# A change to a kernel

A Trainium2 kernel in raw Bass. Each change is traced through the code before it is run; then its result is given, and at the end why.

## The inputs

From the reference program:

~~~python
kernel_name = 'mk_adaln_d1_jaxref_r8_dc4506'
_drawn_inputs = setup_inputs
def setup_inputs(seed: int=0):
    np.random.seed(seed)
    _w = jnp.asarray
    def _L0_attn_setup():
        import jax, jax.numpy as jnp
        import numpy as np
        HEADS = 16
        KV_HEADS = 4
        DIM_HEAD = 128
        DIM = 256
        ROPE_BASE = 10000.0
        def rotate_half(t):
            t1, t2 = jnp.split(t, 2, axis=-1)
            return jnp.concatenate((-t2, t1), axis=-1)
        def apply_rotary(t, cos, sin):
            return t * cos + rotate_half(t) * sin
        key = jax.random.key(seed)
        ks = jax.random.split(key, 6)
        b, n = (4, 128)
        s = 1.0 / np.sqrt(DIM)
        x = jax.random.normal(ks[0], (b, n, DIM), dtype=jnp.float32)
        Wq = jax.random.normal(ks[1], (DIM, HEADS * DIM_HEAD), dtype=jnp.float32) * s
        Wk = jax.random.normal(ks[2], (DIM, KV_HEADS * DIM_HEAD), dtype=jnp.float32) * s
        Wv = jax.random.normal(ks[3], (DIM, KV_HEADS * DIM_HEAD), dtype=jnp.float32) * s
        Wo = jax.random.normal(ks[4], (HEADS * DIM_HEAD, DIM), dtype=jnp.float32) * s
        head_scale = 1.0 + 0.02 * jax.random.normal(ks[5], (1, HEADS, 1, 1), dtype=jnp.float32)
        return {'x': x, 'Wq': Wq, 'Wk': Wk, 'Wv': Wv, 'Wo': Wo, 'head_scale': head_scale}
    _L0_attn_in = _L0_attn_setup()
    def _L0_ffn_setup():
        import jax, jax.numpy as jnp
        import numpy as np
        TOP_K = 4
        key = jax.random.key(seed)
        ks = jax.random.split(key, 5)
        H, I, E = (256, 96, 32)
        s = 0.02
        return {'hidden_states': jax.random.normal(ks[0], (1, 128, H), jnp.float32), 'router_w': jax.random.normal(ks[1], (E, H), jnp.float32) * s, 'gate_w': jax.random.normal(ks[2], (E, I, H), jnp.float32) * s, 'up_w': jax.random.normal(ks[3], (E, I, H), jnp.float32) * s, 'down_w': jax.random.normal(ks[4], (E, H, I), jnp.float32) * s}
    _L0_ffn_in = _L0_ffn_setup()
    _L0_c = _w((lambda *s: np.random.randn(*s).astype(np.float32) * 0.05)(4, 256))
    _L0_wmod = _w((lambda *s: np.random.randn(*s).astype(np.float32) * 0.05)(256, 6 * 256) * 256 ** (-0.5))
    _d = {'L0_attn_x': _L0_attn_in['x'], 'L0_attn_Wq': _L0_attn_in['Wq'], 'L0_attn_Wk': _L0_attn_in['Wk'], 'L0_attn_Wv': _L0_attn_in['Wv'], 'L0_attn_Wo': _L0_attn_in['Wo'], 'L0_attn_head_scale': _L0_attn_in['head_scale'], 'L0_ffn_router_w': _L0_ffn_in['router_w'], 'L0_ffn_gate_w': _L0_ffn_in['gate_w'], 'L0_ffn_up_w': _L0_ffn_in['up_w'], 'L0_ffn_down_w': _L0_ffn_in['down_w'], 'L0_c': _L0_c, 'L0_wmod': _L0_wmod}
    _x0 = _d['L0_attn_x']
    _d['L0_attn_x'] = jax.random.normal(jax.random.fold_in(jax.random.key(seed), 1), (4, 1024, 256), dtype=_x0.dtype)
    del _x0
    return _d
def setup_inputs(seed=0):
    import zlib
    import numpy as np
    out = dict(_drawn_inputs(seed))
    spreads = {}
    factors = {'L0_attn_head_scale': 8.0,
     'L0_ffn_router_w': 8.0,
     'L0_ffn_gate_w': 8.0,
     'L0_ffn_up_w': 8.0,
     'L0_ffn_down_w': 8.0}
    for name, (base, spread) in spreads.items():
        noise = np.random.default_rng([zlib.crc32(name.encode()), seed]).standard_normal(out[name].shape)
        drawn = base * np.exp(spread * noise) if base else spread * noise
        out[name] = jnp.asarray(drawn.astype(out[name].dtype))
    for name, factor in factors.items():
        out[name] = (out[name] * factor).astype(out[name].dtype)
    return out
~~~

## The kernel

This version passes the check below. Parts that the changes do not touch are left out, as marked.

~~~python
from contextlib import ExitStack
import concourse.bass as bass
from concourse import mybir
ALU = mybir.AluOpType
ACT = mybir.ActivationFunctionType
AX_X = mybir.AxisListType.X
F32 = mybir.dt.float32
F32R = mybir.dt.float32r
BF16 = mybir.dt.bfloat16
U32 = mybir.dt.uint32
P = 128
B, N, D = 4, 1024, 256
H, KV, DH = 16, 4, 128
G = H // KV
T = N // P
KD = D // P
CH = 4
# ... lines 18 to 24 left out
ONE = 1
# ... lines 26 to 33 left out
def tile_order(n):
    nj, proj, unit, order = n % T + 1, projected_in(n), n // CH + 1, []
    before = projected_in(n - 1) if n else []
# ... lines 37 to 66 left out
        for step in tile_order(n):
# ... lines 68 to 86 left out
def attention(nc, x, wq, wk, wv, wo, hscale, c, wmod, cos, sin, ident, causal, rows_dram, modp, wsplit, x1, ident_sb):
    with ExitStack() as ctx:
        def sb(name, shape, dt=F32):
            return ctx.enter_context(nc.sbuf_tensor(name, shape, dt))
        def sem(name):
            return ctx.enter_context(nc.semaphore(name))
# ... lines 93 to 114 left out
        mv = sb("mv", [P, T, 2])
        rstd = sb("rstd", [P, 2, T])
        mhalf = sb("mhalf", [P, T])
        eps = sb("eps", [P, T])
# ... lines 119 to 180 left out
        block = ctx.enter_context(nc.Block())
        @block.sync
        def _(sp):
# ... lines 184 to 225 left out
        def _(pe):
# ... lines 227 to 232 left out
            with pe.Fori(0, B) as b:
# ... lines 234 to 248 left out
                def project(p, unit):
                    kv, c = divmod(unit, T // CH)
                    into = bank("project", p, unit)
# ... lines 252 to 254 left out
                    if p == "V":
                        for t in range(CH):
                            tok = (c * CH + t) * P
# ... lines 258 to 266 left out
                def scores(n, h):
# ... lines 268 to 271 left out
                    tok = (i % CH) * P
# ... lines 273 to 279 left out
                def turn(n, j):
# ... lines 281 to 283 left out
                    into = bank("turn", n, j)
# ... lines 285 to 295 left out
                def project_out(n, half):
                    bank_free("out", n, half)
                    into = bank("out", n, half)
# ... lines 299 to 331 left out
        def _(act):
# ... lines 333 to 401 left out
        def _(dve):
# ... lines 403 to 506 left out
        def _(pool):
# ... lines 508 to 562 left out
def prepare(nc, ctx, sb, sem, wq, wk, wv, wo, hscale, c, wmod, cos, sin, ident, causal, wsplit,
# ... lines 564 to 592 left out
    with block_cm as block:
        @block.sync
        def _(sp):
# ... lines 596 to 631 left out
        def _(act):
            act.wait_ge(mod_loaded, 16 * (KD * B + 1))
            act.activation(c_act[:, 0], c_sb[:], ACT.Exp, scale=-1.0).then_inc(exp_done, 1)
            for n, kv in enumerate(order):
                act.wait_ge(wraw_loaded[kv % 2], 16 * (3 * KD + 1) * (n // 2 + 1))
                if n >= 2:
                    act.wait_ge(wsplit_stored[kv % 2], 16)
                act.copy(wbuf[:, kv % 2, 0, :], wraw[kv % 2]).then_inc(whi_done, 1)
        @block.vector
        def _(dve):
            dve.memset(mhalf[:], -0.5)
            dve.memset(eps[:], EPS).then_inc(mhalf_set, 1)
            dve.wait_ge(exp_done, 1)
            dve.tensor_scalar(c_act[:, 1], c_act[:, 0], 1.0, None, ALU.add).then_inc(silu_steps, 1)
# ... lines 646 to 648 left out
            dve.tensor_tensor(c_act[:, 0], c_act[:, 2], c_sb[:], ALU.mult).then_inc(silu_steps, 1)
# ... lines 650 to 668 left out
            for half, dest in enumerate((ga, gb)):
                src = s_ps[:, half, :]
                dve.wait_ge(gate_filled, half + 1)
                dve.tensor_scalar(signs[0], src, 0.0, 2.0, ALU.is_ge, ALU.mult).then_inc(gate_steps, 1)
                dve.wait_ge(gate_steps, steps + 1)
                dve.tensor_scalar(signs[2], signs[0], -1.0, None, ALU.add).then_inc(gate_steps, 1)
                dve.wait_ge(gate_steps, steps + 2)
                dve.tensor_tensor(signs[1], src, signs[2], ALU.mult).then_inc(gate_steps, 1)
                dve.wait_ge(gate_steps, steps + 3)
                dve.scalar_tensor_tensor(out=dest[:].rearrange("p b d -> p (b d)") if half == 0 else swapped[:].rearrange("p s w -> p (s w)"),
                                         in0=signs[1], scalar=0.25, in1=signs[2],
                                         op0=ALU.max, op1=ALU.mult).then_inc(gate_steps, 1)
# ... lines 681 to 684 left out
            for bb in range(B):
                dve.wait_ge(gate_filled, 3 + bb)
                dve.tensor_copy(shift_row[:, bb, :], rows_ps[bb][:, 0:D]).then_inc(gate_steps, 1)
                dve.tensor_scalar(scale_row[:, bb, :], rows_ps[bb][:, D:2 * D], 1.0, None, ALU.add).then_inc(gate_steps, 1)
            split_low(3)
        @block.gpsimd
        def _(pool):
            pool.wait_ge(const_loaded, 16 * 5)
            pool.tensor_copy(causal_sb[:], causal_f)
            pool.tensor_copy(identb_sb[:], ident_sb[:]).then_inc(mhalf_set, 1)
            pool.wait_ge(mhalf_set, 2)
        @block.tensor
        def _(pe):
            pe.wait_ge(silu_steps, 3)
            pe.wait_ge(mod_loaded, 16 * (KD * B + 1))
            for sec in range(6):
                for half in range(KD):
                    col = (sec * KD + half) * B
                    for k in range(KD):
                        last = pe.matmul(modp_ps[:, col:col + B], wm[:, k, sec * D + half * P:sec * D + (half + 1) * P],
                                         c_act[:, 0, k, :], start=(k == 0), stop=(k == KD - 1))
            last.then_inc(modp_filled, 1)
            pe.wait_ge(wide_done, 1)
            for half, sec in enumerate((2, 5)):
                for bb in range(B):
                    for k in range(KD):
                        last = pe.matmul(s_ps[:, half, bb * D:(bb + 1) * D], c_wide[:, k, bb, :],
                                         wm[:, k, sec * D:(sec + 1) * D], start=(k == 0), stop=(k == KD - 1))
                last.then_inc(gate_filled, 1)
            pe.wait_ge(gate_steps, 1)
            for bb in range(B):
                for k in range(KD):
                    last = pe.matmul(rows_ps[bb][:, :], c_wide[:, k, bb, :], wm[:, k, 3 * D:5 * D], start=(k == 0), stop=(k == KD - 1))
                last.then_inc(gate_filled, 1)
E, TOPK, FI = 32, 4, 96
# ... lines 720 to 725 stand in the diff
    with ExitStack() as ctx:
        def sb(name, shape, dt=F32):
            return ctx.enter_context(nc.sbuf_tensor(name, shape, dt))
        def sem(name):
            return ctx.enter_context(nc.semaphore(name))
        def bank(name, dt=F32):
            return ctx.enter_context(nc.psum_tensor(name, [P, 512], dt))
        banks = [bank(f"bank{i}") for i in range(8)]
        wgu = sb("wgu", [P, KD, E, 2 * FI])
        wd = sb("wd", [P, E, D])
        x_all = sb("x_all", [P, B * T, D])
        w4_all = sb("w4_all", [P, B * T + FU, TOPK])
        hot_all = sb("hot_all", [P, B * T, TOPK, E], BF16)
# ... lines 739 to 745 stand in the diff
        experts(nc, banks, idtab, h2, ydram, wgu, wd, etab, offtab, ident_sb)
        combine(nc, x_all, rows_dram, ydram, out, w4_all, pos_all)
def route_tokens(nc, banks, gw, uw, dw, wgu, wd, x1, x_all, rows_dram, rw, idtab, h2, tri, iota_e, ebase, tokens, ident_sb,
                 w4_all, hot_all, rank_all, totals, iota_m, etab, offtab, pos_all):
    EG = 2
    WFILLS = EG + EG // 2
    with ExitStack() as ctx:
        sb = lambda name, shape, dt=F32: ctx.enter_context(nc.sbuf_tensor(name, shape, dt))
        sem = lambda name: ctx.enter_context(nc.semaphore(name))
        work = sb("work", [P, 3, T * D])
        xb, hb = (work[:, k].rearrange("p (t d) -> p t d", d=D) for k in range(2))
        hbt = work[:, 2].rearrange("p (t k c) -> p t k c", k=KD, c=P)
        mod = sb("mod", [P, 2, D])
        rwr = sb("rwr", [P, D])
        rwt = sb("rwt", [P, KD, E])
        st = sb("st", [P, B * T, 6])
        mv = sb("mv2", [P, B * T, 2])
        rstd = sb("rstd2", [P, 2, B * T])
        mhalf = sb("mhalf2", [P, B * T])
        eps = sb("eps2", [P, B * T])
# ... lines 766 to 769 left out
        at_f = sb("at_f", [P, T, TOPK])
        diff = sb("diff", [P, T, TOPK])
        e4 = sb("e4", [P, T, TOPK])
        esum = sb("esum", [P, 2, T])
        hot = sb("hot", [P, T, TOPK, E])
        mask = sb("mask", [P, T, E], BF16)
        runsum = sb("runsum", [P, E], BF16)
# ... lines 777 to 781 left out
        slot_u = sb("slot_u", [P, T, TOPK], U32)
        tok = sb("tok", [P, B * T], U32)
        tokb = sb("tokb", [P, T], U32)
        tri_sb = sb("tri_sb", [P, P], BF16)
        tri_f = work[:, 2, 0:P]
        ones = sb("ones", [P, P], BF16)
        iota_sb = sb("iota_sb", [P, E])
        ebase_sb = sb("ebase_sb", [P, E])
        M = NSLOT_TILES
# ... lines 791 to 801 left out
        tile_e = sb("tile_e", [P, 3, M])
        packed = sb("packed", [P, PACK - 1, M // PACK])
        off_f = sb("off_f", [P, 4, M])
# ... lines 805 to 807 left out
        graw = sb("graw", [P, 2, 2, EG, D])
        draw = sb("draw", [P, 2, EG, KD, FI])
        raw_loaded = [sem("raw_loaded0"), sem("raw_loaded1")]
        turned = sem("turned")
        weight_copied = sem("weight_copied")
# ... lines 813 to 817 left out
        block = ctx.enter_context(nc.Block())
        @block.sync
        def _(sp):
            sp.dma_start(rwr[0:E, :], rw).then_inc(s["const2"], 16)
            sp.dma_start(tri_f, tri).then_inc(s["const2"], 16)
            sp.dma_start(iota_sb[:], iota_e).then_inc(s["const2"], 16)
            sp.dma_start(ebase_sb[:], ebase).then_inc(s["const2"], 16)
            sp.dma_start(tok[:], tokens).then_inc(s["const2"], 16)
            sp.dma_start(iota_m_sb[:], iota_m).then_inc(s["const2"], 16)
            for b in range(B):
                sp.dma_start(x_all[:, b * T:(b + 1) * T], x1[b:b + 1].rearrange("o (t p) d -> p (o t) d", p=P)).then_inc(x_loaded[b], 16)
            sp.wait_ge(s["zeroed"], 1)
            sp.dma_start(idtab.rearrange("(p n) o -> p (n o)", p=P), zero.bitcast(U32)).then_inc(s["tab_set"], 16)
            sp.sem_inc(s["h2_stored"], ONE)
            def load_weights(g):
                for k, w in enumerate((gw, uw)):
                    sp.dma_start(graw[0:FI, g % 2, k], w[g * EG:(g + 1) * EG].rearrange("e i d -> i e d")).then_inc(raw_loaded[g % 2], 16)
                for e in range(EG):
                    sp.dma_start(draw[:, g % 2, e], dw[g * EG + e].rearrange("(k p) i -> p k i", p=P)).then_inc(raw_loaded[g % 2], 16)
            for g in range(2):
                load_weights(g)
            with sp.Fori(0, B) as b:
                sp.wait_ge(s["h2_stored"], ONE + b * 16)
                for k in range(2):
                    sp.dma_start(mod[:, k, :], rows_dram[k + 1:k + 2, bass.ds(b, 1), :].rearrange("a b d -> a (b d)").broadcast_to([P, D])).then_inc(s["mod_loaded2"], 16)
                sp.wait_ge(s["h2_done"], b + 1)
                sp.dma_start(h2[bass.ds(b, 1), :, :].rearrange("o (t p) d -> p (o t) d", p=P), hb).then_inc(s["h2_stored"], 16)
            for g in range(2, E // EG):
                sp.wait_ge(turned, WFILLS * (g - 1))
                load_weights(g)
            sp.wait_ge(s["h2_stored"], ONE + 16 * B)
            sp.wait_ge(s["tab_set"], 16)
        @block.vector
        def _(dve):
# ... lines 852 to 857 left out
            dve.tensor_copy(rwt[:].rearrange("p k e -> p (k e)"), banks[7][:, 0:KD * E]).then_inc(s["rwt_done"], 1)
            dve.wait_ge(s["const2"], 16 * 6)
            dve.tensor_copy(tri_sb[:], tri_f).then_inc(s["runsum_done"], ONE)
# ... lines 861 to 869 left out
            with dve.Fori(0, B) as b:
                tiles = bass.ds(b * T, T)
                dve.wait_ge(s["mod_loaded2"], b * 32 + 32)
                for t in range(T):
                    at = bass.ds(b * T + t, 1)
# ... lines 875 to 879 left out
                dve.tensor_tensor(hb, xb, mod[:, 1:2, :].broadcast_to([P, T, D]), ALU.mult).then_inc(s["scaled2"], 1)
                dve.wait_ge(s["scaled2"], b + 1)
                dve.tensor_tensor(hb, hb, mod[:, 0:1, :].broadcast_to([P, T, D]), ALU.add).then_inc(s["h2_done"], 1)
                dve.wait_ge(s["logits_filled"], b + 1)
                dve.tensor_copy(logits[:].rearrange("p t e -> p (t e)"), banks[4][:, 0:T * E]).then_inc(s["logits_copied"], 1)
                dve.wait_ge(s["logits_copied"], b + 1)
# ... lines 886 to 890 left out
                dve.tensor_tensor(diff[:], top[:, :, 0:TOPK], top[:, :, 0:1].broadcast_to([P, T, TOPK]), ALU.subtract).then_inc(s["diff_done"], 1)
# ... lines 892 to 895 left out
                dve.tensor_copy(at_f[:], top_at[:, :, 0:TOPK]).then_inc(s["atf_done"], 1)
# ... lines 897 to 902 left out
                dve.tensor_reduce(mask[:], hot[:].rearrange("p t j e -> p t e j"), AX_X, ALU.max).then_inc(s["mask_done"], 1)
                dve.tensor_copy(hot_all[:, tiles].rearrange("p t j e -> p (t j e)"), hot[:].rearrange("p t j e -> p (t j e)")).then_inc(s["hotall_done"], 1)
                dve.wait_ge(s["mask_done"], b + 1)
                dve.tensor_reduce(batch_sum[:], mask[:].rearrange("p t e -> p e t"), AX_X, ALU.add).then_inc(s["bsum_done"], 1)
                dve.wait_ge(s["e4_done"], b + 1)
                dve.tensor_reduce(esum[:, 0, :], e4[:], AX_X, ALU.add).then_inc(s["esum_done"], 1)
# ... lines 909 to 911 left out
                dve.tensor_tensor(w4_all[:, tiles], e4[:], esum[:, 1, :].rearrange("p (t o) -> p t o", o=1).broadcast_to([P, T, TOPK]),
                                  ALU.mult).then_inc(s["w4_done"], 1)
                dve.wait_ge(s["rank_filled"], b + 1)
                dve.tensor_copy(rank[:].rearrange("p t e -> p (t e)"), banks[5][:, 0:T * E]).then_inc(s["rank_copied"], 1)
                dve.wait_ge(s["rank_copied"], b + 1)
                dve.tensor_copy(rank_all[:, tiles].rearrange("p t e -> p (t e)"), rank[:].rearrange("p t e -> p (t e)")).then_inc(s["rankall_done"], 1)
                dve.tensor_tensor(slot[:], rank[:], ebase_sb[:].rearrange("p (o e) -> p o e", o=1).broadcast_to([P, T, E]),
                                  ALU.add).then_inc(s["slot_done"], 1)
# ... lines 920 to 924 left out
                dve.tensor_reduce(slot_f[:], slots[:], AX_X, ALU.add).then_inc(s["slotf_done"], 1)
                dve.wait_ge(s["slotf_done"], b + 1)
                dve.wait_ge(s["slots_free"], ONE + b)
                dve.tensor_copy(slot_u[:], slot_f[:]).then_inc(s["slotu_done"], 1)
                dve.tensor_tensor(runsum[:], runsum[:], batch_sum[:], ALU.add).then_inc(s["runsum_done"], 1)
            dve.wait_ge(s["totals_filled"], 1)
            dve.tensor_copy(totals[:], banks[7][:, 0:E]).then_inc(s["totals_filled"], 1)
            dve.wait_ge(s["totals_filled"], 2)
            dve.wait_ge(s["h2_stored"], ONE + 16 * B)
            dve.wait_ge(s["logits_filled"], B)
            dve.wait_ge(s["tab_set"], 16)
            count = [0]
            def step(ins):
                count[0] += 1
                ins.then_inc(step_done, 1)
                dve.wait_ge(step_done, count[0])
            wide = lambda ap, n: ap.rearrange("p (o e) -> p o e", o=1).broadcast_to([P, n, E])
            step(dve.memset(ones_e[:], 1.0))
            step(dve.tensor_scalar(padded[:], totals[:], float(P - 1), None, ALU.add))
# ... lines 944 to 946 left out
            step(dve.tensor_tensor_scan(upto[:], ones_e[:], ntiles[:], 0.0, ALU.mult, ALU.add))
            step(dve.tensor_tensor(base[:, 0], upto[:], ntiles[:], ALU.subtract))
            step(dve.tensor_scalar(base[:, 1], base[:, 0], float(P), None, ALU.mult))
            step(dve.tensor_tensor(place[:], rank_all[:], wide(base[:, 1], B * T), ALU.add))
            for j in range(TOPK):
                last = dve.tensor_tensor(places[:, :, j, :], hot_all[:, :, j, :], place[:], ALU.mult)
            step(last)
            step(dve.tensor_reduce(pos_f[:], places[:], AX_X, ALU.add))
            step(dve.tensor_copy(pos_all[:, 0:B * T], pos_f[:]))
            step(dve.memset(pos_all[:, B * T:], 0))
            step(dve.memset(w4_all[:, B * T:], 0.0))
            step(dve.tensor_tensor(passed, wide(upto[:], M), iota_m_sb[:].rearrange("p (m o) -> p m o", o=1).broadcast_to([P, M, E]), ALU.is_le))
            step(dve.tensor_reduce(tile_e[:, 0], passed, AX_X, ALU.add))
            step(dve.tensor_tensor(passed, passed, wide(ntiles[:], M), ALU.mult))
            step(dve.tensor_reduce(off_f[:, 0], passed, AX_X, ALU.add))
            step(dve.tensor_scalar(tile_e[:, 1], tile_e[:, 0], float(E - 1), None, ALU.min))
            e_of = lambda k: tile_e[:, 1].rearrange("p (w k) -> p w k", k=PACK)[:, :, k]
            for k in range(PACK - 1):
                high = e_of(PACK - 1) if k == 0 else packed[:, k - 1]
# ... lines 966 to 1063 stand in the diff
        sem = lambda name: ctx.enter_context(nc.semaphore(name))
        ids = [sb(f"ids{u}", [P, 1], U32) for u in range(FU)]
        xg = [sb(f"xg{u}", [P, D]) for u in range(FU)]
        xt = sb("xt", [P, FU, KD, P])
        sig = sb("sig", [P, FU, FI])
        act_out = sb("act_out", [P, FU, FI])
        at = sb("at", [P, FU, P])
# ... lines 1071 to 1077 stand in the diff
        x_copied = sem("x_copied")
        gu_done = sem("gu_done")
        silu_done = sem("silu_done")
        prod_done = sem("prod_done")
        p_turned = sem("p_turned")
        p_copied = sem("p_copied")
        y_done = sem("yt_done")
        y_copied = sem("y_copied")
        M = NSLOT_TILES
        block = ctx.enter_context(nc.Block())
        h2_rows = h2.rearrange("b n d -> (b n) d")
        x_ps = banks[0:2]
        gu_ps = banks[2:4]
        p_ps = banks[4:6]
        y_ps = banks[6:8]
        def stepped(eng, step, lag=0):
            for m in range(2 * FU):
                step(m, m % FU, True)
            with eng.Fori(2, M // FU) as g:
                for u in range(FU):
                    step(g * FU + u, u, False)
            for m in range(M, M + lag):
# ... lines 1100 to 1119 stand in the diff
            def step(m, u, edge):
                pool.wait_ge(id_loaded[u], (m - u) * (16 // FU) + 16)
                if not edge or m >= FU:
                    pool.wait_ge(x_turned, m - FU + 1)
                pool.sem_inc(gather_go, 1)
                pool.indirect_dma_start(xg[u][:], None, h2_rows, bass.IndirectOffsetOnAxis(ap=ids[u][:], axis=0)).then_inc(gathered[u], 16)
            stepped(pool, step)
        @block.tensor
        def _(pe):
            words = {}
            def expert(m, u, back, edge):
                word, k = divmod((m if edge else u) - back, PACK)
                if (edge, word) not in words:
                    at = word if edge else (m - u) // PACK + word
                    words[edge, word] = pe.value_load(etab[0:1, bass.ds(at, 1)], min_val=0, max_val=(1 << EBITS * PACK) - 1)
                return (words[edge, word] >> EBITS * k) & (E - 1)
            def step(m, u, edge):
                if (m if edge else u) == 0:
                    words.clear()
                if not edge or m < M:
                    pe.wait_ge(gathered[u], (m - u) * (16 // FU) + 16)
                    if not edge or m >= 2:
                        pe.wait_ge(x_copied, m - 1)
                    for k in range(KD):
                        last = pe.transpose(x_ps[u % 2][:, k * P:(k + 1) * P], xg[u][:, k * P:(k + 1) * P], ident_sb[:])
                    last.then_inc(x_turned, 1)
                if not edge or 1 <= m < M + 1:
                    q, v = m - 1, (u - 1) % FU
                    e = expert(m, u, 1, edge)
                    pe.wait_ge(x_copied, q + 1)
                    if not edge or q >= 2:
# ... lines 1151 to 1155 left out
                if not edge or 2 <= m < M + 2:
# ... lines 1157 to 1160 left out
                    pe.transpose(p_ps[v % 2][0:FI, 0:P], act_out[:, v, :], ident_sb[:]).then_inc(p_turned, 1)
                if not edge or 3 <= m < M + 3:
# ... lines 1163 to 1167 left out
                    pe.matmul(y_ps[v % 2][:, 0:D], at[0:FI, v, :], wd[0:FI, bass.ds(e, 1), :].rearrange("p o c -> p (o c)"),
                              start=True, stop=True).then_inc(y_done, 1)
            stepped(pe, step, 3)
        @block.scalar
        def _(act):
            def step(m, u, edge):
                if not edge or m < M:
                    act.wait_ge(x_turned, m + 1)
                    if not edge or m >= FU:
                        act.wait_ge(gu_done, m - FU + 1)
                    act.copy(xt[:, u].rearrange("p k t -> p (k t)"), x_ps[u % 2][:, 0:D]).then_inc(x_copied, 1)
                if not edge or 1 <= m < M + 1:
                    q, v = m - 1, (u - 1) % FU
                    act.wait_ge(gu_done, q + 1)
                    act.activation(sig[:, v, :], gu_ps[v % 2][:, 0:FI], ACT.Silu).then_inc(silu_done, 1)
                if not edge or 2 <= m < M + 2:
                    q, v = m - 2, (u - 2) % FU
                    act.wait_ge(p_turned, q + 1)
                    if not edge or q >= FU:
                        act.wait_ge(y_done, q - FU + 1)
                    act.copy(at[0:FI, v, :], p_ps[v % 2][0:FI, 0:P]).then_inc(p_copied, 1)
            stepped(act, step, 2)
        @block.vector
        def _(dve):
            def step(m, u, edge):
                if not edge or 1 <= m < M + 1:
                    q, v = m - 1, (u - 1) % FU
                    dve.wait_ge(silu_done, q + 1)
                    if not edge or q >= FU:
                        dve.wait_ge(p_turned, q - FU + 1)
                    dve.tensor_tensor(act_out[:, v, :], gu_ps[v % 2][:, FI:2 * FI], sig[:, v, :], ALU.mult).then_inc(prod_done, 1)
                if not edge or 3 <= m < M + 3:
# ... lines 1200 to 1206 stand in the diff
    with ExitStack() as ctx:
        sb = lambda name, shape, dt=F32: ctx.enter_context(nc.sbuf_tensor(name, shape, dt))
        sem = lambda name: ctx.enter_context(nc.semaphore(name))
        CU = 4
        yg = [[sb(f"yg{u}_{j}", [P, D]) for j in range(TOPK)] for u in range(CU)]
        acc = sb("cacc", [P, CU, D])
        gb = sb("gb", [P, B, D])
        pos = [sb(f"pos{u}", [P, TOPK], U32) for u in range(CU)]
        w4 = sb("w4", [P, CU, TOPK])
        gb_loaded = sem("gb_loaded")
# ... lines 1217 to 1223 left out
        block = ctx.enter_context(nc.Block())
        @block.sync
        def _(sp):
            sp.dma_start(gb[:].rearrange("p b d -> p (b d)"), rows_dram[0:1].rearrange("a b d -> a (b d)").broadcast_to([P, B * D])).then_inc(gb_loaded, 16)
            with sp.Fori(0, B) as b:
                for i in range(0, T, CU):
                    sp.wait_ge(added, b * T + i + CU)
                    sp.dma_start(out[bass.ds(b, 1), i * P:(i + CU) * P, :].rearrange("o (t p) d -> p (o t) d", p=P),
                                 x_all[:, bass.ds(b * T + i, CU), :]).then_inc(stored, 16)
            sp.wait_ge(stored, 16 * B * T // CU)
        @block.gpsimd
        def _(pool):
            with pool.Fori(0, B) as b:
                for i in range(T):
                    u = i % CU
                    pool.wait_ge(pos_done, b * T + i + 1)
                    pool.sem_inc(gather_go, 1)
                    for j in range(TOPK):
                        pool.indirect_dma_start(yg[u][j][:], None, ydram, bass.IndirectOffsetOnAxis(ap=pos[u][:, j:j + 1], axis=0)).then_inc(y_gathered[u], 16)
        @block.vector
        def _(dve):
            dve.wait_ge(gb_loaded, 16)
            def positions(t, u):
                dve.tensor_copy(w4[:, u, :], w4_all[:, bass.ds(t, 1), :].rearrange("p o j -> p (o j)")).then_inc(w4_done, 1)
                dve.tensor_copy(pos[u][:], pos_all[:, bass.ds(t, 1), :].rearrange("p o j -> p (o j)")).then_inc(pos_done, 1)
            for u in range(CU):
                positions(u, u)
            with dve.Fori(0, B) as b:
                for i in range(T):
                    u, t, n = i % CU, b * T + i, i * (TOPK + 1)
                    per = T * (TOPK + 1)
                    dve.wait_ge(w4_done, t + 1)
                    dve.wait_ge(y_gathered[u], b * (16 * TOPK * T // CU) + 16 * TOPK * (i // CU + 1))
                    dve.tensor_scalar(acc[:, u, :], yg[u][0][:], w4[:, u, 0:1], None, ALU.mult).then_inc(summed, 1)
                    for j in range(1, TOPK):
                        dve.wait_ge(summed, b * per + n + j)
                        dve.scalar_tensor_tensor(out=acc[:, u, :], in0=yg[u][j][:], scalar=w4[:, u, j:j + 1], in1=acc[:, u, :],
                                                 op0=ALU.mult, op1=ALU.add).then_inc(summed, 1)
                    dve.wait_ge(summed, b * per + n + TOPK)
                    dve.tensor_tensor(acc[:, u, :], acc[:, u, :], gb[:, bass.ds(b, 1), :].rearrange("p o d -> p (o d)"),
                                      ALU.mult).then_inc(summed, 1)
                    dve.wait_ge(summed, b * per + n + TOPK + 1)
                    x = x_all[:, bass.ds(t, 1), :].rearrange("p o d -> p (o d)")
                    dve.tensor_tensor(x, x, acc[:, u, :], ALU.add).then_inc(added, 1)
                    positions(t + CU, u)
def build(nc, x, wq, wk, wv, wo, hscale, rw, gw, uw, dw, c, wmod, cos, sin, ident, causal, tri, iota_e, ebase, iota_m, tokens, out):
    dram = lambda name, shape, dt=F32: nc.dram_tensor(name, shape, dt).ap()
# ... lines 1271 to 1274 left out
    idtab = dram("idtab", [NTOK * E, 1], U32)
    ydram = dram("ydram", [NSLOT_TILES * P, D])
    with ExitStack() as ctx:
        modp = ctx.enter_context(nc.sbuf_tensor("modp", [P, 6, KD, B], F32))
        ident_sb = ctx.enter_context(nc.sbuf_tensor("ident_sb", [P, P], F32))
# ... lines 1280 to 1314 left out
~~~

## The check

Each version is built for the chip and then run in the instruction-level simulator with its race detector on. The run must end, and the outputs must be finite and agree with the reference within bounds. A version can fail by a data race, a semaphore race, a deadlock, NaN or inf, wrong values, a read of memory that it has not written, or a refusal by the build. The simulator fills memory that was never written with NaN and refuses most reads of bytes that still belong to an earlier tile. The race detector takes semaphore waits and drains, with what follows from them, as order. Queue order serves between TensorE's matmuls and transposes, except in the row-tile case below; on another engine it does not order a compute instruction's write after an earlier compute instruction's read, whatever the distance. It also counts as data races, when nothing orders them, two engines on one PSUM bank and 32-partition quadrant, reads included; two matmuls from different row tiles of one tiling mode into one bank and quadrant; and two Pool instructions in which different Q7 cores both read or both write the same 16 partitions, the cores being counted from each operand's start partition. A wait on an engine's compute instruction covers its earlier compute instructions. Most reads of SBUF or PSUM bytes last written under another tensor's name are refused, padding included.

## Change 1, to the kernel above

~~~diff
--- before.py
+++ after.py
@@ -720,6 +720,7 @@
 NTOK = B * N
 NSLOT_TILES = NTOK * TOPK // P + E
 PACK, EBITS = 4, 5
+ID_TILES = NTOK * E // P
 FU = 8
 STORE_LAG = FU - 1
 def route(nc, x1, rows_dram, rw, gw, uw, dw, idtab, h2, ydram, out, tri, iota_e, ebase, iota_m, tokens, ident_sb):
@@ -739,7 +740,7 @@
         rank_all = sb("rank_all", [P, B * T, E])
         totals = sb("totals", [P, E])
         etab = sb("etab", [P, NSLOT_TILES // PACK], mybir.dt.int32)
-        offtab = sb("offtab", [P, NSLOT_TILES], mybir.dt.int32)
+        offtab = sb("offtab", [P, NSLOT_TILES // 2], mybir.dt.int32)
         pos_all = sb("pos_all", [P, B * T + FU, TOPK], U32)
         route_tokens(nc, banks, gw, uw, dw, wgu, wd, x1, x_all, rows_dram, rw, idtab, h2, tri, iota_e, ebase, tokens, ident_sb,
                      w4_all, hot_all, rank_all, totals, iota_m, etab, offtab, pos_all)
@@ -966,98 +967,11 @@
                 step(dve.scalar_tensor_tensor(out=packed[:, k], in0=high, scalar=float(1 << EBITS), in1=e_of(PACK - 2 - k), op0=ALU.mult, op1=ALU.add))
             step(dve.tensor_copy(etab[:], packed[:, PACK - 2]))
             step(dve.tensor_tensor(off_f[:, 1], iota_m_sb[:], off_f[:, 0], ALU.subtract))
-            step(dve.tensor_scalar(off_f[:, 2], off_f[:, 1], float(P), None, ALU.mult))
-            step(dve.scalar_tensor_tensor(out=off_f[:, 3], in0=tile_e[:, 1], scalar=float(NTOK), in1=off_f[:, 2], op0=ALU.mult, op1=ALU.add))
-            step(dve.tensor_scalar(tile_e[:, 2], off_f[:, 3], float(NTOK * E - P), None, ALU.min))
-            step(dve.tensor_copy(offtab[:], tile_e[:, 2]))
-        @block.scalar
-        def _(act):
-            with act.Fori(0, B) as b:
-                for q in range(T // 2):
-                    act.wait_ge(s["turned2"], b * (T // 2) + q + 1)
-                    act.copy(hbt[:, 2 * q:2 * q + 2].rearrange("p t k c -> p (t k c)"), banks[q][:]).then_inc(s["turn2_copied"], 1)
-                act.wait_ge(s["diff_done"], b + 1)
-                act.activation(e4[:], diff[:], ACT.Exp).then_inc(s["e4_done"], 1)
-            for g in range(E // EG):
-                for i in range(WFILLS):
-                    filled = banks[g % 2 * WFILLS + i]
-                    act.wait_ge(turned, WFILLS * g + i + 1)
-                    if i < EG:
-                        act.copy(wgu[:, :, g * EG + i, :], filled[:, 0:4 * FI].rearrange("p (k c) -> p k c", k=KD)).then_inc(weight_copied, 1)
-                    else:
-                        e = g * EG + 2 * (i - EG)
-                        act.copy(wd[0:FI, e:e + 2, :].rearrange("p e d -> p (e d)"), filled[0:FI, :]).then_inc(weight_copied, 1)
-        @block.tensor
-        def _(pe):
-            pe.wait_ge(s["const2"], 16 * 6)
-            for k in range(KD):
-                last = pe.transpose(banks[7][:, k * E:(k + 1) * E], rwr[0:E, k * P:(k + 1) * P], ident_sb[0:E, 0:E])
-            last.then_inc(s["rw_turned"], 1)
-            pe.wait_ge(s["rwt_done"], 1)
-            pe.wait_ge(s["zeroed"], 1)
-            with pe.Fori(0, B) as b:
-                pe.wait_ge(s["h2_done"], b + 1)
-                for q in range(T // 2):
-                    for t in (2 * q, 2 * q + 1):
-                        for k in range(KD):
-                            c = ((t % 2) * KD + k) * P
-                            last = pe.transpose(banks[q][:, c:c + P], hb[:, t, k * P:(k + 1) * P], ident_sb[:])
-                    last.then_inc(s["turned2"], 1)
-                pe.wait_ge(s["turn2_copied"], (b + 1) * (T // 2))
-                for t in range(T):
-                    for k in range(KD):
-                        last = pe.matmul(banks[4][:, t * E:(t + 1) * E], hbt[:, t, k, :], rwt[:, k, :], start=(k == 0), stop=(k == KD - 1))
-                last.then_inc(s["logits_filled"], 1)
-                pe.wait_ge(s["runsum_done"], b + ONE)
-                pe.wait_ge(s["mask_done"], b + 1)
-                for t in range(T):
-                    out = banks[5][:, t * E:(t + 1) * E]
-                    pe.matmul(out, ones[:], runsum[:], start=True, stop=False)
-                    for before in range(t):
-                        pe.matmul(out, ones[:], mask[:, before, :], start=False, stop=False)
-                    last = pe.matmul(out, tri_sb[:], mask[:, t, :], start=False, stop=True)
-                last.then_inc(s["rank_filled"], 1)
-            pe.wait_ge(s["runsum_done"], B + ONE)
-            pe.matmul(banks[7][:, 0:E], ones[:], runsum[:], start=True, stop=True).then_inc(s["totals_filled"], 1)
-            pe.wait_ge(s["logits_copied"], B)
-            pe.wait_ge(s["rank_copied"], B)
-            pe.wait_ge(s["turn2_copied"], B * (T // 2))
-            for g in range(E // EG):
-                pe.wait_ge(raw_loaded[g % 2], 16 * (2 + EG) * (g // 2 + 1))
-                for i in range(WFILLS):
-                    into = banks[g % 2 * WFILLS + i]
-                    if g >= 2:
-                        pe.wait_ge(weight_copied, WFILLS * (g - 2) + i + 1)
-                    for k in range(KD):
-                        for w in range(2):
-                            if i < EG:
-                                last = pe.transpose(into[:, (2 * k + w) * FI:(2 * k + w + 1) * FI],
-                                                    graw[0:FI, g % 2, w, i, k * P:(k + 1) * P], ident_sb[0:FI, 0:FI])
-                            else:
-                                last = pe.transpose(into[0:FI, (2 * w + k) * P:(2 * w + k + 1) * P],
-                                                    draw[:, g % 2, 2 * (i - EG) + w, k, :], ident_sb[:])
-                    last.then_inc(turned, 1)
-        @block.gpsimd
-        def _(pool):
-            pool.wait_ge(s["tab_set"], 16)
-            pool.wait_ge(s["zeroed"], 1)
-            pool.wait_ge(s["const2"], 16 * 6)
-            pool.wait_ge(s["mean2"], 1)
-            pool.tensor_tensor(rstd[:, 0, :], mv[:, :, 1], eps[:], ALU.add).then_inc(s["var2"], 1)
-            pool.wait_ge(s["var2"], 1)
-            pool.tensor_tensor(rstd[:, 1, :], rstd[:, 0, :], mhalf[:], ALU.pow).then_inc(s["rstd2_done"], 1)
-            pool.sem_inc(s["slots_free"], ONE)
-            with pool.Fori(0, B) as b:
-                pool.tensor_copy(tokb[:], tok[:, bass.ds(b * T, T)]).then_inc(s["tokb_done"], 1)
-                pool.wait_ge(s["tokb_done"], b + 1)
-                pool.wait_ge(s["slotu_done"], b + 1)
-                pool.sem_inc(s["scatter_go"], 1)
-                for t in range(T):
-                    for j in range(TOPK):
-                        pool.indirect_dma_start(idtab, bass.IndirectOffsetOnAxis(ap=slot_u[:, t, j:j + 1], axis=0),
-                                                tokb[:, t:t + 1], None).then_inc(s["scattered"], 16)
-                pool.wait_ge(s["scattered"], (b + 1) * 16 * T * TOPK)
-                pool.sem_inc(s["slots_free"], 1)
+            step(dve.scalar_tensor_tensor(out=off_f[:, 3], in0=tile_e[:, 1], scalar=float(NTOK // P), in1=off_f[:, 1], op0=ALU.mult, op1=ALU.add))
+            step(dve.tensor_scalar(tile_e[:, 2], off_f[:, 3], float(ID_TILES - 1), None, ALU.min))
+            pairs = tile_e[:, 2].rearrange("p (w k) -> p w k", k=2)
+            step(dve.scalar_tensor_tensor(out=off_f[:, 2, 0:M // 2], in0=pairs[:, :, 1], scalar=float(ID_TILES), in1=pairs[:, :, 0], op0=ALU.mult, op1=ALU.add))
+            step(dve.tensor_copy(offtab[:], off_f[:, 2, 0:M // 2]))
 def experts(nc, banks, idtab, h2, ydram, wgu, wd, etab, offtab, ident_sb):
     with ExitStack() as ctx:
         sb = lambda name, shape, dt=F32: ctx.enter_context(nc.sbuf_tensor(name, shape, dt))
@@ -1071,7 +985,7 @@
         y = sb("y", [P, FU, D])
         id_loaded = [sem(f"id_loaded{u}") for u in range(FU)]
         gathered = [sem(f"gathered{u}") for u in range(FU)]
-        y_stored = [sem(f"y_stored{u}") for u in range(FU)]
+        y_stored = [sem(f"y_stored{u}") for u in range(FU // 2)]
         gather_go = sem("gather_go")
         sp_go = sem("sp_go")
         x_turned = sem("x_turned")
@@ -1100,20 +1014,27 @@
                 step(m, m % FU, True)
         @block.sync
         def _(sp):
+            pair = [None]
             def step(m, u, edge):
                 if not edge or m < M:
-                    off = sp.value_load(offtab[0:1, bass.ds(m, 1)], min_val=0, max_val=NTOK * E - P)
+                    if u % 2 == 0:
+                        at = m // 2 if edge else (m - u) // 2 + u // 2
+                        pair[0] = sp.value_load(offtab[0:1, bass.ds(at, 1)], min_val=0, max_val=ID_TILES * ID_TILES - 1)
+                        off = pair[0] & (ID_TILES - 1)
+                    else:
+                        off = (pair[0] >> ID_TILES.bit_length() - 1) & (ID_TILES - 1)
                     if not edge or m >= FU:
                         sp.wait_ge(gathered[u], (m - FU - u) * (16 // FU) + 16)
                         sp.sem_inc(sp_go, 1)
-                    sp.dma_start(ids[u][:], idtab[bass.ds(off, P), :]).then_inc(id_loaded[u], 16)
-                if not edge or m >= STORE_LAG:
+                    sp.dma_start(ids[u][:], idtab[bass.ds(off * P, P), :]).then_inc(id_loaded[u], 16)
+                if (not edge or m >= STORE_LAG) and (u - STORE_LAG) % 2 == 1:
                     q, v = m - STORE_LAG, (u - STORE_LAG) % FU
                     sp.wait_ge(y_copied, q + 1)
                     sp.sem_inc(sp_go, 1)
-                    sp.dma_start(ydram[bass.ds(q * P, P), :], y[:, v, :]).then_inc(y_stored[v], 16)
+                    sp.dma_start(ydram[bass.ds((q - 1) * P, 2 * P), :].rearrange("(t p) d -> p t d", p=P),
+                                 y[:, v - 1:v + 1, :]).then_inc(y_stored[v // 2], 16)
             stepped(sp, step, STORE_LAG)
-            for u in range(FU):
+            for u in range(FU // 2):
                 sp.wait_ge(y_stored[u], 16 * (M // FU))
         @block.gpsimd
         def _(pool):
@@ -1200,7 +1121,7 @@
                     q, v = m - 3, (u - 3) % FU
                     dve.wait_ge(y_done, q + 1)
                     if not edge or q >= FU:
-                        dve.wait_ge(y_stored[v], (m - 3 - v) * (16 // FU))
+                        dve.wait_ge(y_stored[v // 2], (m - 3 - v) * (16 // FU))
                     dve.tensor_copy(y[:, v, :], y_ps[v % 2][:, 0:D]).then_inc(y_copied, 1)
             stepped(dve, step, 3)
 def combine(nc, x_all, rows_dram, ydram, out, w4_all, pos_all):
~~~

### Trace

1. Hunks in diff order.
   - Constants: adds `ID_TILES = NTOK * E // P`.
   - `route`: `offtab` shrinks from `NSLOT_TILES` to `NSLOT_TILES // 2` int32 columns.
   - `route_tokens`: the offset arithmetic works in tiles and packs two per word, touching `off_f`, `tile_e` and `offtab`. The same hunk (98 old lines, 11 new) removes the `@block.scalar`, `@block.tensor` and `@block.gpsimd` bodies of `route_tokens`.
   - `experts`: `y_stored` drops from FU to FU // 2 semaphores. The sync body loads one word per two tiles, splits it, and stores two `y` tiles per DMA.
   - `experts` vector body: waits on `y_stored[v // 2]`.

2. Offset numbers. NTOK = 4096, E = 32 and P = 128, so ID_TILES = 1024 and M = 4096*4/128 + 32 = 160. `off_f[:, 3]` = tile_e * 32 + off_f[:, 1], and the next line clamps it to 1023. A pair word is at most 1023*1024 + 1023 = 1048575, below 2^24. The Trainium skill's VectorE page gives fp32 compute as exact below 2^24, so the packing is exact. `pairs[:, :, k]` has 80 columns, as do `off_f[:, 2, 0:M // 2]` and `offtab`. The input `tile_e[:, 2]` is written by the step before, and each `step` waits on its own count. The arithmetic closes.

3. Does the decode agree? `ID_TILES.bit_length() - 1` is 11 - 1 = 10, and subtraction binds tighter than `>>`, so the shift is by 10. The even tile takes `& 1023` and the odd tile takes `>> 10 & 1023`. The DMA start is `off * P`, at most 1023*128 = 130944, and with 128 rows it ends at 131072 = NTOK * E. In the loop, m = 16 and u = 0 gives word 8, and u = 7 reuses the word loaded at u = 6 (16 // 2 + 3 = 11). The last tiles, 158 and 159, share word 79. All are inside 80 columns.

4. Do the paired stores cover each tile once? The condition `(u - 7) % 2 == 1` holds for even u.
   - The first is m = 8: q = 1, v = 1, rows 0 to 255 from `y[:, 0:2]`, incrementing `y_stored[0]`.
   - A middle trip, m = 82 with u = 2: q = 75, v = 3, tiles 74 and 75, incrementing `y_stored[1]`.
   - The tail runs to m = 166: q = 159, v = 7, `y_stored[3]`.
   Each pair semaphore receives 20 stores, 320 in all, which equals 16 * (M // FU) = 16 * 20.

5. Is `y` reuse ordered? The vector body at q = 8, v = 0 waits for `y_stored[0]` >= 8 * 2 = 16, the full first pair store, before overwriting slot 0. At q = 9, v = 1 it waits for the same 16. A second store of that pair needs `y_copied` 10, after both waits, so increments do not mix. The sync store at m needs `y_copied` m - 6, whose chain needs gathers only up to about tile m - 4, and their ids are already issued. No cycle is added in `experts`.

6. Next the removed bodies, with the waits that go with them. After the hunk, `route_tokens` keeps `@block.sync` and `@block.vector`. The new text goes straight from `step(dve.tensor_copy(offtab[:], off_f[:, 2, 0:M // 2]))` to `def experts`. Could the bodies reappear elsewhere in the diff? The line accounting says no. The next hunk starts at 1071 before and 985 after, a shift of -86, made of +1 from the constant and -87 from this hunk. No other hunk adds them.

7. Which increments are lost? The tensor body held the increments of `s["rw_turned"]`, `s["turned2"]`, `s["logits_filled"]`, `s["rank_filled"]` and `turned`, and the first increment of `s["totals_filled"]`. The scalar body held `s["turn2_copied"]`, `s["e4_done"]` and `weight_copied`. The gpsimd body held `s["rstd2_done"]`, `s["slots_free"]`, `s["scattered"]` and others.

8. Which kept waits need them?
   - Vector, trip b = 0: `dve.wait_ge(s["logits_filled"], b + 1)` needs 1. Its only printed increment was `last.then_inc(s["logits_filled"], 1)` in the removed tensor body, so the value stays 0.
   - Later in the same trip, `dve.wait_ge(s["e4_done"], b + 1)`, `dve.wait_ge(s["rank_filled"], b + 1)` and `dve.wait_ge(s["slots_free"], ONE + b)` have also lost their producers.
   - Sync, after its batch loop: at g = 2, `sp.wait_ge(turned, WFILLS * (g - 1))` needs 3. The only increment was `last.then_inc(turned, 1)`, removed.
   - `turned` is created by `turned = sem("turned")` in this function, so the transposes of another stage cannot satisfy it.

9. Can something fail before the hang? Lines 852 to 857 and 861 to 869 are left out, so whether vector stops at a wait on `rw_turned` or `rstd2_done` is not shown. The copy `dve.tensor_copy(rwt[:]..., banks[7][:, 0:KD * E])` reads a bank that only the removed transposes filled before it in this stage. Were it unguarded it would read bytes not written in this stage. The removed producer's `last.then_inc(s["rw_turned"], 1)` has no printed waiter, so that waiter lies in the left-out lines, and directly before this copy is its natural place. On that reading vector stops even earlier, and sync stops at `sp.wait_ge(s["h2_done"], b + 1)` because vector never produces `hb`.

10. Does any other engine lift the stall? Scalar, tensor and gpsimd have no instructions in this block. `experts` follows with its own block and its own semaphores, and none of its increments names a `route_tokens` semaphore. Even if those engines ran ahead, `turned` and `logits_filled` would stay at 0.

11. Is there a build reason to stop first? The new vector operands are SBUF float32 with at most 160 elements per partition. The `y` source `y[:, v - 1:v + 1, :]` keeps partitions in dim 0. The destination rearrangement is on the DRAM side, which satisfies the DMA page's rule on partition steps. `y_stored` and `offtab` both shrink. Nothing printed calls for a refusal, though a build that detects an unmet wait would report the same fault.

12. Weighing. The pair packing and paired stores hold on every index tried. The removal of three engine bodies leaves vector and sync waits with no increment on any schedule. A read of unfilled `banks[7]` is possible only if the left-out lines lack its guard, so it ranks lower. The forecast is that the run never ends: vector and sync hang in `route_tokens`.

Verdict before the run: it deadlocks (chance of passing: 2 in 100).

### Result

The version deadlocked.

~~~text
DeadlockException: Deadlock detected!
simulate(): machine quiescent with 17 timeline(s) still parked — deadlock:
  core 0 I-10632: parked on SemWait { wait: SyncWait { sync_type: semaphore, id: 169, ant_name: Some("q_rw_turned"), wait_mode: sem_ge_imm, wait_value: Some(1), wait_reg: None }, receive_overhead_ns: 7 }
  core 0 I-11069: parked on SemWait { wait: SyncWait { sync_type: semaphore, id: 97, ant_name: Some("barrier_Pool_Activation_PE_DVE_SP_release"), wait_mode: sem_ge_imm, wait_value: Some(1), wait_reg: None }, receive_overhead_ns: 4 }
  core 0 I-11071: parked on SemWait { wait: SyncWait { sync_type: semaphore, id: 97, ant_name: Some("barrier_Pool_Activation_PE_DVE_SP_release"), wait_mode: sem_ge_imm, wait_value: Some(1), wait_reg: None }, receive_overhead_ns: 12 }
[cut]
~~~

## Trying a fix

Steps 6, 7 and 9 found it: `q_rw_turned`, parked at 1 by I-10632, lost its increment with the removed tensor body. The barrier-release waits of I-11069 and I-11071 likely follow; the message is cut. All three bodies must return; the packed offsets and paired stores stay.

~~~diff
--- before.py
+++ after.py
@@ -973,4 +973,92 @@
             step(dve.scalar_tensor_tensor(out=off_f[:, 2, 0:M // 2], in0=pairs[:, :, 1], scalar=float(ID_TILES), in1=pairs[:, :, 0], op0=ALU.mult, op1=ALU.add))
             step(dve.tensor_copy(offtab[:], off_f[:, 2, 0:M // 2]))
+        @block.scalar
+        def _(act):
+            with act.Fori(0, B) as b:
+                for q in range(T // 2):
+                    act.wait_ge(s["turned2"], b * (T // 2) + q + 1)
+                    act.copy(hbt[:, 2 * q:2 * q + 2].rearrange("p t k c -> p (t k c)"), banks[q][:]).then_inc(s["turn2_copied"], 1)
+                act.wait_ge(s["diff_done"], b + 1)
+                act.activation(e4[:], diff[:], ACT.Exp).then_inc(s["e4_done"], 1)
+            for g in range(E // EG):
+                for i in range(WFILLS):
+                    filled = banks[g % 2 * WFILLS + i]
+                    act.wait_ge(turned, WFILLS * g + i + 1)
+                    if i < EG:
+                        act.copy(wgu[:, :, g * EG + i, :], filled[:, 0:4 * FI].rearrange("p (k c) -> p k c", k=KD)).then_inc(weight_copied, 1)
+                    else:
+                        e = g * EG + 2 * (i - EG)
+                        act.copy(wd[0:FI, e:e + 2, :].rearrange("p e d -> p (e d)"), filled[0:FI, :]).then_inc(weight_copied, 1)
+        @block.tensor
+        def _(pe):
+            pe.wait_ge(s["const2"], 16 * 6)
+            for k in range(KD):
+                last = pe.transpose(banks[7][:, k * E:(k + 1) * E], rwr[0:E, k * P:(k + 1) * P], ident_sb[0:E, 0:E])
+            last.then_inc(s["rw_turned"], 1)
+            pe.wait_ge(s["rwt_done"], 1)
+            pe.wait_ge(s["zeroed"], 1)
+            with pe.Fori(0, B) as b:
+                pe.wait_ge(s["h2_done"], b + 1)
+                for q in range(T // 2):
+                    for t in (2 * q, 2 * q + 1):
+                        for k in range(KD):
+                            c = ((t % 2) * KD + k) * P
+                            last = pe.transpose(banks[q][:, c:c + P], hb[:, t, k * P:(k + 1) * P], ident_sb[:])
+                    last.then_inc(s["turned2"], 1)
+                pe.wait_ge(s["turn2_copied"], (b + 1) * (T // 2))
+                for t in range(T):
+                    for k in range(KD):
+                        last = pe.matmul(banks[4][:, t * E:(t + 1) * E], hbt[:, t, k, :], rwt[:, k, :], start=(k == 0), stop=(k == KD - 1))
+                last.then_inc(s["logits_filled"], 1)
+                pe.wait_ge(s["runsum_done"], b + ONE)
+                pe.wait_ge(s["mask_done"], b + 1)
+                for t in range(T):
+                    out = banks[5][:, t * E:(t + 1) * E]
+                    pe.matmul(out, ones[:], runsum[:], start=True, stop=False)
+                    for before in range(t):
+                        pe.matmul(out, ones[:], mask[:, before, :], start=False, stop=False)
+                    last = pe.matmul(out, tri_sb[:], mask[:, t, :], start=False, stop=True)
+                last.then_inc(s["rank_filled"], 1)
+            pe.wait_ge(s["runsum_done"], B + ONE)
+            pe.matmul(banks[7][:, 0:E], ones[:], runsum[:], start=True, stop=True).then_inc(s["totals_filled"], 1)
+            pe.wait_ge(s["logits_copied"], B)
+            pe.wait_ge(s["rank_copied"], B)
+            pe.wait_ge(s["turn2_copied"], B * (T // 2))
+            for g in range(E // EG):
+                pe.wait_ge(raw_loaded[g % 2], 16 * (2 + EG) * (g // 2 + 1))
+                for i in range(WFILLS):
+                    into = banks[g % 2 * WFILLS + i]
+                    if g >= 2:
+                        pe.wait_ge(weight_copied, WFILLS * (g - 2) + i + 1)
+                    for k in range(KD):
+                        for w in range(2):
+                            if i < EG:
+                                last = pe.transpose(into[:, (2 * k + w) * FI:(2 * k + w + 1) * FI],
+                                                    graw[0:FI, g % 2, w, i, k * P:(k + 1) * P], ident_sb[0:FI, 0:FI])
+                            else:
+                                last = pe.transpose(into[0:FI, (2 * w + k) * P:(2 * w + k + 1) * P],
+                                                    draw[:, g % 2, 2 * (i - EG) + w, k, :], ident_sb[:])
+                    last.then_inc(turned, 1)
+        @block.gpsimd
+        def _(pool):
+            pool.wait_ge(s["tab_set"], 16)
+            pool.wait_ge(s["zeroed"], 1)
+            pool.wait_ge(s["const2"], 16 * 6)
+            pool.wait_ge(s["mean2"], 1)
+            pool.tensor_tensor(rstd[:, 0, :], mv[:, :, 1], eps[:], ALU.add).then_inc(s["var2"], 1)
+            pool.wait_ge(s["var2"], 1)
+            pool.tensor_tensor(rstd[:, 1, :], rstd[:, 0, :], mhalf[:], ALU.pow).then_inc(s["rstd2_done"], 1)
+            pool.sem_inc(s["slots_free"], ONE)
+            with pool.Fori(0, B) as b:
+                pool.tensor_copy(tokb[:], tok[:, bass.ds(b * T, T)]).then_inc(s["tokb_done"], 1)
+                pool.wait_ge(s["tokb_done"], b + 1)
+                pool.wait_ge(s["slotu_done"], b + 1)
+                pool.sem_inc(s["scatter_go"], 1)
+                for t in range(T):
+                    for j in range(TOPK):
+                        pool.indirect_dma_start(idtab, bass.IndirectOffsetOnAxis(ap=slot_u[:, t, j:j + 1], axis=0),
+                                                tokb[:, t:t + 1], None).then_inc(s["scattered"], 16)
+                pool.wait_ge(s["scattered"], (b + 1) * 16 * T * TOPK)
+                pool.sem_inc(s["slots_free"], 1)
 def experts(nc, banks, idtab, h2, ydram, wgu, wd, etab, offtab, ident_sb):
     with ExitStack() as ctx:
~~~

The restored bodies supply `rw_turned` and every other lost increment, with the counts of the passing kernel. The deadlock hid the packed offsets and paired stores, which now run for the first time. Their words stay below 2^24, decoded tiles end within 1023, and each pair semaphore reaches 320 after both slots have waited. The remaining risk is a race or an offset-range refusal in `experts`; the recount makes either unlikely. Chance of passing: 90 in 100.

The patched version passed the check.

The run confirms that returning the three bodies lifts the stall, and that the packed offsets and paired stores finish in the simulator with the right values and no reported race (the patched version was not run on a chip). The patch cures the fault: the lost work returns with its own signals, and no wait is added beyond those that the three bodies had in the passing kernel. It gives up none of the packing or pairing. The shorter `offtab` and the four `y_stored` semaphores were not tested alone.

## Why change 1 failed

The deciding rule is that a wait for at least a count that the semaphore's increments never reach does not end, here a wait for 1 on a semaphore that nothing increments; it comes from the code and the message. Before the change the increments that went missing came from bodies of the same block. The Trainium skill's page on debugging hangs lists unsatisfiable semaphore waits as a cause of hangs, so a chip would stall too (not run).

The trace in hindsight. The forecast was right, and by the real cause. Steps 6 to 8 decided it: the shift of +1 - 87 = -86 shows that the bodies did not move, and the kept waits lost their producers. The printed part of the message shows none of the waits that step 8 quotes.

Step 9 rested on left-out lines and guessed a `rw_turned` waiter before the `rwt` copy. The message confirms a wait on that semaphore, though not its place, and the run stalls rather than failing first on an unfilled `banks[7]`. The printed part does not show where sync stopped.

The patched version keeps the packing and paired stores, which bears out the conclusions of steps 2 to 5 and 11 for the build and the simulator only. Step 11 is wrong in one detail that does not touch the verdict: it calls the new vector operands float32, but the destination `offtab` is int32.

To carry over. When a diff that reworks one engine's arithmetic also deletes other engines' bodies in the same block, list every semaphore those bodies increment, look for waits on them in the bodies that stay, and check whether the increments that are left still reach each count. Check by the hunk line counts whether the deleted bodies reappear elsewhere.
